# A change to a kernel

A Trainium2 kernel in raw Bass. Each change is traced through the code before it is run; then its result is given, and at the end why.

## The inputs

From the reference program:

~~~python
kernel_name = 'mk_metaformer_d2_conv_nchw128_r4_ab1854'
~~~

The reference program's inputs, by name, type and shape:

~~~text
x: float32 [2, 32, 64, 64]
L0_conv_e0b0c1: float32 [32, 32, 3, 3]
L0_conv_e0b0c2: float32 [32, 32, 3, 3]
L0_conv_e0b1c1: float32 [32, 32, 3, 3]
L0_conv_e0b1c2: float32 [32, 32, 3, 3]
L0_conv_e1b0c1: float32 [32, 32, 3, 3]
L0_conv_e1b0c2: float32 [32, 32, 3, 3]
L0_conv_e1b0ds: float32 [32, 32, 1, 1]
L0_conv_e1b1c1: float32 [32, 32, 3, 3]
L0_conv_e1b1c2: float32 [32, 32, 3, 3]
L0_conv_e2b0c1: float32 [32, 32, 3, 3]
L0_conv_e2b0c2: float32 [32, 32, 3, 3]
L0_conv_e2b0ds: float32 [32, 32, 1, 1]
L0_conv_e2b1c1: float32 [32, 32, 3, 3]
L0_conv_e2b1c2: float32 [32, 32, 3, 3]
L0_conv_dec0w: float32 [32, 32, 2, 2]
L0_conv_dec1w: float32 [32, 32, 2, 2]
L0_ffn_gate_w: float32 [16, 32]
L0_ffn_gate_b: float32 [16]
L0_ffn_weight1: float32 [16, 33, 128]
L0_ffn_weight2: float32 [16, 129, 32]
L1_conv_Wv: float32 [32, 32]
L1_conv_bv: float32 [32]
L1_conv_Wom: float32 [32, 108]
L1_conv_bom: float32 [108]
L1_conv_Wo: float32 [32, 32]
L1_conv_gamma: float32 [32]
L1_conv_beta: float32 [32]
L1_conv_Wc: float32 [32, 32]
L1_ffn_gate_w: float32 [16, 32]
L1_ffn_gate_b: float32 [16]
L1_ffn_weight1: float32 [16, 33, 128]
L1_ffn_weight2: float32 [16, 129, 32]
~~~

## The kernel

This version passes the check below. Parts that the changes do not touch are left out, as marked.

~~~python
import itertools
from contextlib import ExitStack
import numpy as np
import concourse.bass as bass
from concourse import mybir
F32 = mybir.dt.float32
I32 = mybir.dt.int32
ALU = mybir.AluOpType
ACT = mybir.ActivationFunctionType
AX_X = mybir.AxisListType.X
NI, C, HW = 2, 32, 64
R = 4
NY = HW // R
COLS = NI * NY * HW
BANK = 512
NQ = COLS // BANK
EXP, TOPK, HID = 16, 8, 128
TOK = 1024
LOW = -3.0e38
FAR = -1.0e30
G, K, CG = 4, 9, 8
TAPS = K * R * HW
XC, NXC, X0 = 10, 13, -65
NYP, YS0 = 64, -64
XP = XC // 2
TRI = 3 * R * HW
PROWS = 2 * NYP + HW
PCOLS = XC * NXC + HW
WB = HW + XC - 1
PLANE = PROWS * CG * PCOLS
TAPS_FULL = (9, 1, 4)
TAPS_TWO = (6, 2, 2)
LEAD = 2
ZERO = NI * G * PLANE // (128 * 4)
BN_S = float(1.0 / np.sqrt(1.0 + 0.001))
S1 = ["e0b0c1", "e0b0c2", "e0b1c1", "e0b1c2", "e1b0c2", "e1b1c1", "e1b1c2", "e2b0c2", "e2b1c1", "e2b1c2"]
S2 = ["e1b0c1", "e2b0c1"]
DS = ["e1b0ds", "e2b0ds"]
DEC = ["dec0w", "dec1w"]
RAW3 = (len(S1) + len(S2)) * 288
RAWN = RAW3 + 2 * 32 + 2 * 128
def columns(*sizes):
    at, out = 0, {}
    for name, n in sizes:
        out[name] = (at, at + n)
        at += n
    return out, at
CONST, NCONST = columns(
    ("ident", 128), ("chan_mean", 128), ("row_mean", 128), ("same_expert", 128), ("to_expert", 32),
    ("from_expert", 128), ("quarter", 4), ("parity", 2), ("rowsel", 4), ("colsel", 4), ("half", 4),
    ("eps6", 1), ("eps5", 1), ("tapoff", 1), ("ytab", 2 * NYP), ("xtab", XC * NXC),
    ("yabove", 2 * NYP), ("ybelow", 2 * NYP), ("xabove", XP * NXC), ("xbelow", XP * NXC), ("taprow", 3),
    ("fromend", XP * NXC), ("fromstart", XP * NXC), ("notx", 1), ("noty", 1),
    ("xlow", NXC), ("xhigh", NXC))
def constants():
    t = np.zeros((128, NCONST), np.float32)
    def put(name, a):
        lo, hi = CONST[name]
        t[:a.shape[0], lo:hi] = a
    p = np.arange(128)
    put("ident", np.eye(128))
    put("chan_mean", (p[:, None] // 32 == p[None] // 32) / 32.0)
    put("row_mean", (p[:, None] % 32 == p[None] % 32) / 4.0)
    n, q, e = p // 64, p // 16 % 4, p % 16
    same = (n[:, None] == n[None]) & (e[:, None] == e[None])
    put("same_expert", same)
    m = np.arange(32)
    put("to_expert", (n[:, None] == m[None] // 16) & (e[:, None] == m[None] % 16))
    put("from_expert", (m[:, None] // 16 == n[None]) & (m[:, None] % 16 == e[None]))
    put("quarter", q[:, None] == np.arange(4)[None])
    put("parity", q[:, None] % 2 == np.arange(2)[None])
    put("rowsel", p[:, None] // 32 == np.arange(4)[None])
    put("colsel", p[:, None] // 8 % 4 == np.arange(4)[None])
    put("half", np.tile(np.eye(2).reshape(1, 4), (128, 1)))
    put("eps6", np.full((128, 1), 1e-6))
    put("eps5", np.full((128, 1), 1e-5))
    j = np.arange(108) % 27
    k = j % 9
    put("tapoff", np.where(j < 9, k % 3 - 1, np.where(j < 18, k // 3 - 1, 0))[:, None])
    ys = YS0 + np.arange(2 * NYP)
    xs = X0 + np.arange(XC * NXC)
    put("ytab", np.tile(-ys, (128, 1)))
    put("xtab", np.tile(-xs, (128, 1)))
    sp, xp = np.concatenate([ys[0::2], ys[1::2]]), xs[::2]
    put("yabove", np.tile(-sp - 1, (9, 1)))
    put("ybelow", np.tile(sp - 1, (9, 1)))
    put("xabove", np.tile(-xp - 2, (9, 1)))
    put("xbelow", np.tile(xp - 1, (9, 1)))
# ... lines 89 to 92 left out
    put("fromend", np.tile(XP - np.arange(XP * NXC) % XP, (128, 1)))
    put("fromstart", np.tile(np.arange(XP * NXC) % XP + 1, (128, 1)))
    put("xlow", np.tile(-(xs[::XC] + XC), (128, 1)))
    put("xhigh", np.tile(xs[::XC] - 1, (128, 1)))
    return t
def metaformer_kernel(nc, x, convw, gate_w, gate_b, w1, w2, w2b, wv, bv, wom, bom, wo, gamma, beta,
                      wct, consts, out, taps=None):
    with ExitStack() as ctx:
        def sb(name, shape, dt=F32):
            return ctx.enter_context(nc.sbuf_tensor(name, shape, dt))
        def sem(name):
            return ctx.enter_context(nc.semaphore(name))
        planes = nc.dram_tensor("planes", [NI * G * PLANE], F32, kind="Internal").ap()
        om_dram = nc.dram_tensor("om_dram", [108, NI, NY, R * HW], F32, kind="Internal").ap()
        smp_dram = nc.dram_tensor("smp_dram", [NI * G * NY, R * CG * HW], F32, kind="Internal").ap()
        short_dram = nc.dram_tensor("short_dram", [128, COLS], F32, kind="Internal").ap()
        X = sb("X", [128, COLS])
# ... lines 110 to 121 left out
        def area(at, n):
            return arena[:, at:at + n]
        def const(name, parts=128):
            lo, hi = CONST[name]
            return cst[0:parts, lo:hi]
        ident = const("ident")
        raw1 = area(43360, 96).rearrange("p (w c) -> p w c", w=3)
        Wom_r = area(43456, 108)
        raw = area(0, RAWN)
        Tw = area(3776, 3840)
        Sw = area(7616, 1536)
        Ew = area(9152, 512)
        Dw = area(30736, 1024)
        A = [area(10176 + i * 2376, 2376).rearrange("p (n y x) -> p n y x", n=NI, y=NY + 2) for i in range(3)]
        B = [area(26000 + i * 680, 680).rearrange("p (n y x) -> p n y x", n=NI, y=10) for i in range(3)]
        D = [area(28040 + i * 216, 216).rearrange("p (n y x) -> p n y x", n=NI, y=6) for i in range(3)]
        up = area(28688, 2048)
        XCt = area(19200, COLS)
        SQ = area(21248, COLS)
        U = area(23296, COLS)
        W1s = area(31760, 2048)[0:33, :].rearrange("p (e h) -> p e h", e=EXP)
        W2s = area(33808, 512).rearrange("p (e o) -> p e o", e=EXP)
        W2b = area(34320, 16)[0:32, :]
        gb = area(34336, 1)
        graw = area(34338, 16)
        Gw = area(34354, 256).rearrange("p (r h j) -> p r h j", r=R, h=2)
        Gh = area(34610, 64).rearrange("p (h j) -> p h j", h=2)
        LG = area(34680, 1032)
        LGr = area(35712, 1032)
        Ee = area(36744, 1024)
        E2 = area(37768, 1024)
        Pm = area(38792, 1024)
        XTs = area(39816, 2048).rearrange("p (j m) -> p j m", j=16)
        PTs = area(41864, 1024).rearrange("p (j m) -> p j m", j=8)
        FX = area(42888, 470)
        OMs = area(6912, 8192)[0:108, :].rearrange("p (n y r x) -> p n y r x", n=NI, y=NY, r=R)
        VAL = area(15104, COLS)
        T2 = area(17152, COLS)
        SMP = area(25344, COLS)
        SHT = area(27392, COLS)
# ... lines 162 to 175 left out
        NACT = XP * NXC + 3
# ... lines 177 to 180 left out
        kinds = area(36580, 4)[0:NYP, :].rearrange("p (i h) -> p i h", i=2)
        packed = area(36586, NXC)[0:NYP, :]
        rng_cmp = area(36740, 2 * (NXC + NYP))[0:1, :]
        packed_i = packed_i_sb[:, :]
        zeros = area(36744, ZERO)
        zero_bank = area(43264, BANK)
        psA = ctx.enter_context(nc.psum_tensor("psA", [128, COLS], F32))
        psW = ctx.enter_context(nc.psum_tensor("psW", [128, 2, BANK], F32))
        T0 = ctx.enter_context(nc.psum_tensor("T0", [128, BANK], F32))
        T1 = ctx.enter_context(nc.psum_tensor("T1", [128, BANK], F32))
        x_in, cst_in, raw_in, small_in = sem("x_in"), sem("cst_in"), sem("raw_in"), sem("small_in")
        ffn_in = sem("ffn_in")
        zeroed, planes_zero = sem("zeroed"), sem("planes_zero")
        borders = sem("borders")
        w_zero, w_ready, t_ready = sem("w_zero"), sem("w_ready"), sem("t_ready")
        bd_ready = sem("bd_ready")
        ln_mean, ln_cent, ln_sq, ln_var = sem("ln_mean"), sem("ln_cent"), sem("ln_sq"), sem("ln_var")
        ln_std, ln_rstd, ln_out = sem("ln_std"), sem("ln_rstd"), sem("ln_out")
        conv_sum, evac_act, evac_dve, conv_res = sem("conv_sum"), sem("evac_act"), sem("evac_dve"), sem("conv_res")
        up_sum, up_relu, up_mix = sem("up_sum"), sem("up_relu"), sem("up_mix")
        x_upd = sem("x_upd")
        f_gw, f_xt, f_xts, f_lg, f_lgs = sem("f_gw"), sem("f_xt"), sem("f_xts"), sem("f_lg"), sem("f_lgs")
        f_top, f_ex, f_cand, f_ct, f_pack = sem("f_top"), sem("f_ex"), sem("f_cand"), sem("f_ct"), sem("f_pack")
        f_back, f_msk, f_max, f_rest = sem("f_back"), sem("f_msk"), sem("f_max"), sem("f_rest")
        f_exp, f_exp2, f_den, f_rden, f_dif, f_p = (sem("f_exp"), sem("f_exp2"), sem("f_den"), sem("f_rden"),
                                                    sem("f_dif"), sem("f_p"))
        f_pt, f_pts, f_pool, f_pooled = sem("f_pt"), sem("f_pts"), sem("f_pool"), sem("f_pooled")
        f_h, f_gelu, f_o, f_ob, f_ot, f_obs, f_y = (sem("f_h"), sem("f_gelu"), sem("f_o"), sem("f_ob"),
                                                    sem("f_ot"), sem("f_obs"), sem("f_y"))
        f_one = sem("f_one")
        d_val, d_vals, d_vst, d_om, d_oma, d_omv, d_omst, d_dxy = (
            sem("d_val"), sem("d_vals"), sem("d_vst"), sem("d_om"), sem("d_oma"), sem("d_omv"), sem("d_omst"),
            sem("d_dxy"))
        d_short, d_ext, d_all, d_rng, d_cmp = sem("d_short"), sem("d_ext"), sem("d_all"), sem("d_rng"), sem("d_cmp")
        d_kext, d_tr, d_reach, d_act, d_words, words_in = (sem("d_kext"), sem("d_tr"), sem("d_reach"), sem("d_act"),
                                                           sem("d_words"), sem("words_in"))
        hat_abs, hx_ready, hx_free, ay_ready, ay_free = (
# ... lines 218 to 229 left out
        def bank(t, q):
            return t[:, q * BANK:(q + 1) * BANK]
        def inner(t, n, y0, ny, step=1, dx=0, w=None, r0=0, r1=128):
            w = w or t.shape[3] - 2
            nn = slice(0, NI) if n is None else slice(n, n + 1)
            return t[r0:r1, nn, y0:y0 + (ny - 1) * step + 1:step, dx:dx + (w - 1) * step + 1:step]
        CONVS = [("e0b0c1", A[0], A[1], None, None, 64), ("e0b0c2", A[1], A[2], A[0], None, 64),
# ... lines 237 to 241 left out
        CHUNKS = []
        counts = {"act": 0, "dve": 0}
        FIRST_CHUNK = []
# ... lines 245 to 250 left out
        def chunk_out(eng, j):
            _, _, who, n = CHUNKS[j]
            eng.wait_ge(evac_act if who == "act" else evac_dve, n)
        def source_chunks(i, q):
            if i == 0:
                return None
            n = FIRST_CHUNK[i] - FIRST_CHUNK[i - 1]
            return FIRST_CHUNK[i - 1] + ((1 if q < 2 else 3) if n == NQ and CONVS[i][5] == 64 else n - 1)
        def chunk_view(size, q):
            return (q // 2, q % 2 * 8, 8) if size == 64 else (None, 0, size // R)
        def psum_view(j, size):
            n, y0, ny = chunk_view(size, CHUNKS[j][1])
            cols = (1 if n is not None else NI) * ny * size
            return bank(psA, j % NQ)[:, 0:cols].rearrange(
                "p (n y x) -> p n y x", n=1 if n is not None else NI, y=ny)
        T3 = Tw.rearrange("p (v k m) -> p v k m", v=len(S1), k=3)
# ... lines 267 to 269 left out
        raw3 = raw[:, 0:RAW3].rearrange("p (v k e o) -> p v k e o", v=12, k=3, e=3)
# ... lines 271 to 273 left out
        OM_ACT = 12
        OM_OUT = [("act" if k % 2 == 0 or k >= 8 else "dve", k // 2 + 1 if k < 8 else k - 3) for k in range(R * NQ)]
        def om_bank(k):
            return [psW[:, 0], psW[:, 1], T0, T1][k % 4][0:108, :].rearrange("p (y x) -> p y x", x=HW)
        def om_rows(k):
            q, r = divmod(k, R)
            return OMs[:, q // 2, q % 2 * 8:q % 2 * 8 + 8, r, :]
# ... lines 281 to 303 left out
        def load_ffn(sp, f):
            if f == 1:
                sp.wait_ge(d_smp, 2 * NQ)
            sp.dma_start(W1s, w1[f].rearrange("e d h -> d e h")).then_inc(ffn_in, 16)
            sp.dma_start(W2s, w2[f, :, 0:HID].rearrange("e h o -> h e o")).then_inc(ffn_in, 16)
            sp.dma_start(W2b, w2b[f]).then_inc(ffn_in, 16)
            sp.dma_start(gb, bass.AP(gate_b.tensor, f * EXP, [[0, 8], [1, EXP], [1, 1]])).then_inc(ffn_in, 16)
            for r in range(R):
                sp.dma_start(graw[32 * r:32 * r + 32, :], gate_w[f]).then_inc(ffn_in, 16)
        FFN_IN = 16 * (4 + R)
# ... lines 314 to 325 left out
                def others(iy0):
                    with eng.Fori(iy0, yhi) as iy:
                        body(cx, iy, nch, eng.snap(pairs))
                        eng.reg_add(pairs, pairs, 1)
# ... lines 330 to 339 left out
        def load_word(eng, word_reg, cx, iy):
            eng.reg_load(word_reg, words[0:1, bass.ds(iy * NXC + cx, 1)])
            return eng.snap(word_reg)
        def hold(eng, value, lo, hi):
            reg = eng.alloc_register(f"held{next(held)}")
            eng.reg_mov(reg, value)
            return eng.snap(reg, min_val=lo, max_val=hi)
        held = itertools.count()
        def row_fields(eng, w, h):
            b = 8 * h
            return (hold(eng, (w >> b) & 7, 0, XP - 1), hold(eng, (w >> (b + 3)) & 7, 1, XP),
                    hold(eng, (w >> (b + 6)) & 1, 0, 1), hold(eng, ((w >> (b + 7)) & 1) * TRI, 0, TRI))
        def by_kind(eng, full, run):
            with eng.If(full > 0):
                run(TAPS_FULL)
                eng.nop()
            with eng.If(full < 1):
                run(TAPS_TWO)
                eng.nop()
        def counters(eng, names=("pairs_run", "chunks_run")):
            regs = []
            for name in names:
                reg = eng.alloc_register(name)
                eng.reg_mov(reg, 0)
                regs.append(reg)
            return regs
        @block.sync
        def _(sp):
            sp.dma_start(cst[:, :], consts).then_inc(cst_in, 16)
            for n in range(NI):
                for r in range(R):
                    src = bass.AP(x.tensor, n * C * HW * HW + r * HW, [[HW * HW, C], [R * HW, NY], [1, HW]])
                    sp.dma_start(X[32 * r:32 * r + 32, n * 1024:(n + 1) * 1024].rearrange(
                        "p (y x) -> p y x", x=HW), src).then_inc(x_in, 16)
            for r in range(R):
                rows = slice(32 * r, 32 * r + 32)
# ... lines 376 to 388 left out
            for l in range(2):
# ... lines 390 to 396 left out
                def load_bands(cx, iy, nch, done):
                    for h in range(2):
                        sp.wait_ge(v_free[h], done + 1)
                        for ng in range(NI * G):
                            src = bass.AP(planes.tensor, (iy * 2 + h) * (CG * PCOLS) + cx * XC + ng * PLANE,
                                          [[R * CG * PCOLS, NY], [PCOLS, R * CG], [1, WB]])
                            sp.dma_start(Vt[16 * ng:16 * ng + 16, h], src).then_inc(v_loaded[h], 16)
                walk(sp, pairs, chunks, load_bands)
                sp.wait_ge(d_smp, NQ * (l + 1))
                sp.dma_start(smp_dram, SMP).then_inc(d_smst, 16)
                sp.wait_ge(d_smst, 16 * (l + 1))
                for ng in range(NI * G):
                    n, g = divmod(ng, G)
                    src = bass.AP(smp_dram.tensor, ng * NY * 2048, [[HW, 32], [2048, NY], [1, HW]])
                    sp.dma_start(VAL[32 * g:32 * g + 32, n * 1024:(n + 1) * 1024].rearrange(
                        "p (y x) -> p y x", x=HW), src).then_inc(d_smld, 16)
                if l == 1:
                    sp.dma_start(SHT, short_dram).then_inc(d_shld, 16)
# ... lines 415 to 425 left out
        def _(pool):
            for r in range(R):
                pool.dma_start(raw[32 * r:32 * r + 32, :], convw).then_inc(raw_in, 16)
            pool.memset(Tw, 0.0).then_inc(w_zero, 1)
            pool.memset(area(7616, 2048), 0.0).then_inc(w_zero, 1)
            pool.memset(Dw, 0.0).then_inc(w_zero, 1)
            pool.wait_ge(w_zero, 3)
            pool.wait_ge(raw_in, 16 * R)
            made = [0]
            def copy(dst, src):
                if made[0]:
                    pool.wait_ge(w_ready, made[0])
                pool.tensor_copy(dst, src).then_inc(w_ready, 1)
                made[0] += 1
            for ro in range(R):
# ... lines 441 to 479 left out
                        def run(kind):
                            _, _, fold = kind
                            with pool.Fori(lo, hi):
                                n = pool.snap(shifts)
                                pool.wait_ge(ay_middle, done * 2 + (h + 1))
                                for i in range(2):
                                    pool.wait_ge(p_part, n + (LEAD + i + 1))
                                    pool.wait_ge(p_ready, n + (LEAD + i))
                                    a, b = (Pt[:, i, o * 256:(o + fold) * 256] for o in (0, fold))
                                    pool.tensor_tensor(a, a, b, ALU.add).then_inc(p_ready, 1)
                                pool.reg_add(shifts, shifts, 2)
                        by_kind(pool, full, run)
                walk(pool, pairs, chunks, folds)
            pool.wait_ge(planes_zero, 16)
        W_ALL = 22 + 4 + 2 * R
        def banded_act(act):
            act.wait_ge(w_zero, 1)
            act.wait_ge(raw_in, 16 * R)
            for r in range(R):
                lo, hi = max(r - 1, 0), min(r + 2, R)
                src = raw3[32 * r:32 * r + 32, 0:len(S1), :, lo - r + 1:hi - r + 1, :]
                act.activation(T3[32 * r:32 * r + 32, :, :, 32 * lo:32 * hi].rearrange("p v k m -> p (v k) m"),
                               src.rearrange("p v k e o -> p (v k) (e o)"), ACT.Copy).then_inc(t_ready, 1)
        def ln_pe(pe, i, src, ready):
            for q in range(NQ):
                ready(pe, q)
                pe.matmul(bank(psA, q), const("chan_mean"), bank(src, q), start=True, stop=True)\
                    .then_inc(ln_mean, 1)
            for q in range(NQ):
                pe.wait_ge(ln_sq, NQ * i + q + 1)
                pe.matmul(bank(psA, q), const("chan_mean"), bank(SQ, q), start=True, stop=True)\
                    .then_inc(ln_var, 1)
        def ln_act(act, i, eps):
            for q in range(NQ):
                act.wait_ge(ln_cent, NQ * i + q + 1)
                act.activation(bank(SQ, q), bank(XCt, q), ACT.Square).then_inc(ln_sq, 1)
            for q in range(NQ):
                act.wait_ge(ln_var, NQ * i + q + 1)
                act.activation(bank(SQ, q), bank(psA, q), ACT.Sqrt, bias=const(eps)).then_inc(ln_std, 1)
        def ln_dve(dve, i, src, ready, dst):
            for q in range(NQ):
                ready(dve, q)
                dve.wait_ge(ln_mean, NQ * i + q + 1)
                dve.tensor_tensor(bank(XCt, q), bank(src, q), bank(psA, q), ALU.subtract).then_inc(ln_cent, 1)
            for q in range(NQ):
                dve.wait_ge(ln_std, NQ * i + q + 1)
                dve.reciprocal(bank(SQ, q), bank(SQ, q)).then_inc(ln_rstd, 1)
                dve.wait_ge(ln_rstd, NQ * i + q + 1)
                o, a, b = dst(q), bank(XCt, q), bank(SQ, q)
                if len(o.shape) == 3:
                    a, b = (t.rearrange("p (y x) -> p y x", x=HW) for t in (a, b))
                dve.tensor_tensor(o, a, b, ALU.mult).then_inc(ln_out, 1)
        def x_loaded(eng, q):
            if q == 0:
                eng.wait_ge(x_in, 16 * NI * R)
        def x_updated(stage):
            return lambda eng, q: eng.wait_ge(x_upd, NQ * stage + q + 1)
        def unet_pe(pe):
            pe.wait_ge(t_ready, R)
            pe.wait_ge(raw_in, 16 * R)
            pe.wait_ge(borders, 18)
            for j, (i, q, _, _) in enumerate(CHUNKS):
                name, src, _, _, ds_src, size = CONVS[i]
                if i == 0:
                    pe.wait_ge(ln_out, 2 if q < 2 else 4)
                else:
                    chunk_out(pe, source_chunks(i, q))
# ... lines 547 to 568 left out
                else:
# ... lines 570 to 575 left out
                    for k in range(3):
                        mm = pe.matmul(ps[0:32], raw3[96:128, len(S1) + v, k, 2, :],
                                       inner(src, n, 0, ny, 2, k, size, r0=96), start=False, stop=True,
                                       skip_group_check=True, tile_position=(96, 0))
                mm.then_inc(conv_sum, 1)
            chunk_out(pe, len(CHUNKS) - 1)
            for h in range(2):
                for l in range(2):
                    o = bank(psA, 0).rearrange("p (n y a x b) -> p n y a x b", n=NI, y=4, a=2, b=2)[:, :, :, h, :, l]
                    for n in range(NI):
                        mm = pe.matmul(o[:, n], D3[:, 0, h, l, :], inner(D[2], n, 1, 4, 1, 1)[:, 0],
                                       start=True, stop=True, skip_group_check=True)
            mm.then_inc(up_sum, 1)
            pe.wait_ge(up_mix, 1)
            for q in range(NQ):
                n, half = divmod(q, 2)
                for h in range(2):
                    for l in range(2):
                        o = bank(psA, q).rearrange("p (y a x b) -> p y a x b", y=4, a=2, b=2)[:, :, h, :, l]
                        mm = pe.matmul(o, D3[:, 1, h, l, :], inner(B[0], n, 1 + 4 * half, 4, 1, 1)[:, 0],
                                       start=True, stop=True, skip_group_check=True)
                mm.then_inc(up_sum, 1)
        def unet_act(act):
            for j, (i, q, who, _) in enumerate(CHUNKS):
# ... lines 600 to 606 left out
            act.wait_ge(up_sum, 1)
            act.activation(bank(up, 0), bank(psA, 0), ACT.Relu, scale=BN_S * BN_S).then_inc(up_relu, 1)
            for q in range(NQ):
                act.wait_ge(up_sum, q + 2)
                if q == 0:
                    act.wait_ge(up_mix, 1)
                act.activation(bank(up, q), bank(psA, q), ACT.Relu, scale=BN_S * BN_S).then_inc(up_relu, 1)
        def unet_dve(dve):
            done = 0
            for j, (i, q, who, _) in enumerate(CHUNKS):
                if who != "dve":
                    continue
                _, _, dst, res, _, size = CONVS[i]
                n, y0, ny = chunk_view(size, q)
                o, rr, ps = inner(dst, n, y0 + 1, ny, 1, 1), inner(res, n, y0 + 1, ny, 1, 1), psum_view(j, size)
                dve.wait_ge(conv_sum, j + 1)
                if i == 1:
                    dve.wait_ge(ln_out, NQ)
                if done:
                    dve.wait_ge(evac_dve, done)
                if size < 64:
                    chunk_out(dve, FIRST_CHUNK[i] - 2)
                for m in range(o.shape[1]):
                    ins = dve.scalar_tensor_tensor(out=o[:, m], in0=ps[:, m], scalar=BN_S, in1=rr[:, m],
                                                   op0=ALU.mult, op1=ALU.add)
                ins.then_inc(conv_res, 1)
                done += 1
                dve.wait_ge(conv_res, done)
                dve.tensor_scalar(o, o, 0.0, None, ALU.max).then_inc(evac_dve, 1)
            dve.wait_ge(evac_dve, done)
            dve.wait_ge(up_relu, 1)
            for n in range(NI):
                o = inner(B[0], n, 1, 8, 1, 1)[:, 0]
                ins = dve.scalar_tensor_tensor(
                    out=o, in0=inner(B[2], n, 1, 8, 1, 1)[:, 0], scalar=BN_S,
                    in1=bank(up, 0)[:, n * 256:(n + 1) * 256].rearrange("p (y x) -> p y x", x=32),
                    op0=ALU.mult, op1=ALU.add)
            ins.then_inc(up_mix, 1)
            for q in range(NQ):
                n, half = divmod(q, 2)
                u3 = bank(up, q).rearrange("p (y x) -> p y x", x=HW)
                dve.wait_ge(up_relu, q + 2)
                dve.scalar_tensor_tensor(out=u3, in0=inner(A[0], n, 1 + 8 * half, 8, 1, 1)[:, 0], scalar=BN_S,
                                         in1=u3, op0=ALU.mult, op1=ALU.add).then_inc(up_mix, 1)
                dve.wait_ge(up_mix, q + 2)
                dve.tensor_tensor(bank(X, q), bank(X, q), bank(up, q), ALU.add).then_inc(x_upd, 1)
# ... lines 653 to 668 left out
        OB = FX[:, 396:460].rearrange("p (h o) -> p h o", h=2)
        def ffn_pe(pe, f):
            for j in range(16):
                pe.wait_ge(ln_out, NQ * (1 if f == 0 else 3) + j // 4 + 1)
                mm = pe.transpose(psA[:, 128 * j:128 * j + 128], U[:, 128 * j:128 * j + 128], ident)
                if j % 4 == 3:
                    mm.then_inc(f_xt, 1)
            pe.wait_ge(f_gw, 2 * f + 2)
            for b in range(2):
                for pr in range(4):
                    for r in range(R):
                        for h in range(2):
# ... lines 681 to 683 left out
                            mm = pe.matmul(o, Gw[:, r, h, :],
                                           U[:, at:at + 128].rearrange("p (y x) -> p y x", x=HW),
                                           start=r == 0 and h == 0, stop=r == 3 and h == 1,
                                           skip_group_check=True, tile_position=(0, 32 * pr))
                mm.then_inc(f_lg, 1)
            pe.wait_ge(f_ex, f + 1)
            pe.matmul(T0[0:32, 0:32], const("to_expert"), spread, start=True, stop=True).then_inc(f_cand, 1)
            pe.wait_ge(f_pack, 2 * f + 2)
            pe.matmul(T1[:, 0:33], const("from_expert", 32), pack, start=True, stop=True).then_inc(f_back, 1)
            pe.wait_ge(f_exp, f + 1)
            pe.matmul(T0[:, 0:1], const("same_expert"), esum, start=True, stop=True).then_inc(f_den, 1)
            for j in range(8):
                pe.wait_ge(f_p, 2 * f + j // 4 + 1)
                mm = pe.transpose(psW[:, j // 4, 128 * (j % 4):128 * (j % 4) + 128], Pm[:, 128 * j:128 * j + 128],
                                  ident)
                if j % 4 == 3:
                    mm.then_inc(f_pt, 1)
            pe.wait_ge(f_xts, NQ * (f + 1))
            pe.wait_ge(f_pts, 2 * (f + 1))
            for n in range(NI):
                for quarter in range(4):
                    for b in range(2):
                        for r in range(R):
                            at = n * 64 + quarter * 16
                            mm = pe.matmul(T1[0:32, n * 16:n * 16 + 16],
# ... lines 709 to 711 left out
                                           skip_group_check=True)
            mm.then_inc(f_pool, 1)
            pe.wait_ge(f_pooled, f + 1)
            for e in range(EXP):
                mm = pe.matmul(T0[:, 2 * e:2 * e + 2], W1s[:, e, :], pooled[:, e:e + 17:16], start=True, stop=True,
                               skip_group_check=True)
            mm.then_inc(f_h, 1)
            pe.wait_ge(f_gelu, f + 1)
            for e in range(EXP):
                mm = pe.matmul(T1[0:32, 2 * e:2 * e + 2], W2s[:, e, :], hid[:, 2 * e:2 * e + 2], start=True,
                               stop=True, skip_group_check=True)
            mm.then_inc(f_o, 1)
            pe.wait_ge(f_ob, f + 1)
            pe.transpose(T0[:, 0:32], oexp, ident[0:32, 0:32]).then_inc(f_ot, 1)
            pe.wait_ge(f_obs, f + 1)
            for q in range(NQ):
                for h in range(2):
                    for r in range(R):
                        o = psA[32 * r:32 * r + 32, q * BANK + h * 256:q * BANK + h * 256 + 256]
                        mm = pe.matmul(o.rearrange("p (b t) -> p b t", b=2), OB[32 * q:32 * q + 32, h, :],
                                       Pm[32 * q:32 * q + 32, :].rearrange("p (b r t) -> p b r t", b=2, r=R)[:, :, r],
                                       start=True, stop=True, skip_group_check=True,
                                       tile_position=(32 * q, 32 * r))
                mm.then_inc(f_y, 1)
        def ffn_act(act, f):
            if f == 0:
# ... lines 738 to 742 left out
            act.wait_ge(f_max, f + 1)
            act.activation(Ee, LG[:, 0:TOK], ACT.Exp, bias=nmax, accum_out=esum).then_inc(f_exp, 1)
            act.wait_ge(f_rest, f + 1)
            act.activation(E2, LGr[:, 0:TOK], ACT.Exp, bias=nmax).then_inc(f_exp2, 1)
            for b in range(2):
                act.wait_ge(f_pt, 2 * f + b + 1)
                act.activation(PTs[:, 4 * b:4 * b + 4, :].rearrange("p j m -> p (j m)"), psW[:, b, :], ACT.Copy)\
                    .then_inc(f_pts, 1)
            act.wait_ge(f_h, f + 1)
            act.activation(hid, T0[:, 0:32], ACT.Gelu).then_inc(f_gelu, 1)
        def ffn_dve(dve, f):
            if f == 0:
# ... lines 755 to 767 left out
            for b in range(2):
                dve.wait_ge(f_lg, 2 * f + b + 1)
                dve.tensor_scalar(LG[:, b * BANK:(b + 1) * BANK], psW[:, b, :], gb, None, ALU.add).then_inc(f_lgs, 1)
            dve.wait_ge(f_lgs, 2 * f + 2)
            dve.wait_ge(f_one, 2 * f + 2)
# ... lines 773 to 778 left out
            dve.wait_ge(f_cand, f + 1)
            dve.tensor_copy(cand, T0[0:32, 0:32]).then_inc(f_ct, 1)
            dve.wait_ge(f_ct, 3 * f + 1)
            dve.max(best, cand).then_inc(f_ct, 1)
# ... lines 783 to 787 left out
            dve.wait_ge(f_back, f + 1)
            dve.tensor_scalar(nmax, T1[:, 32:33], -1.0, None, ALU.mult).then_inc(f_max, 1)
            dve.tensor_tensor(picked.rearrange("p (q j) -> p q j", q=4),
                              T1[:, 0:32].rearrange("p (q j) -> p q j", q=4),
# ... lines 792 to 802 left out
            dve.wait_ge(f_den, f + 1)
            dve.reciprocal(rden, T0[:, 0:1]).then_inc(f_rden, 1)
            dve.wait_ge(f_exp2, f + 1)
            for b in range(2):
# ... lines 807 to 878 left out
            def add_values(n, i):
                pe.wait_ge(m_ready, n + (LEAD + i + 1))
                for q in range(NQ):
                    mm = pe.matmul(bank(psA, q), ident, bank(Mt[:, i % 2], q), start=False, stop=True,
                                   skip_group_check=True)
                mm.then_inc(acc_sum, 1)
# ... lines 885 to 888 left out
                    def run(kind):
                        _, _, left = kind
                        with pe.Fori(lo, hi):
                            n = pe.snap(shifts)
                            for i in range(2):
                                pe.wait_ge(p_ready, n + (LEAD + i + 1))
                                for k in range(left):
                                    mm = pe.matmul(psW[:, i, 0:256], ident, Pt[:, i, k * 256:(k + 1) * 256],
                                                   start=k == 0, stop=k == left - 1, skip_group_check=True)
                                mm.then_inc(w_sum, 1)
                                add_values(n, i - 1)
                            pe.reg_add(shifts, shifts, 2)
# ... lines 901 to 916 left out
        def dcn_act(act, l, pairs, chunks, abses, start_pair, word_reg):
# ... lines 918 to 933 left out
            def hat(dst, src, shift, done):
                act.activation(dst, src, ACT.Abs, bias=shift).then_inc(hat_abs, 1)
                act.wait_ge(hat_abs, act.snap(abses) + 1)
                act.reg_add(abses, abses, 1)
                act.activation(dst, dst, ACT.Relu, bias=1.0, scale=-1.0).then_inc(done, 1)
            def row_hat(iy, h, done):
                act.wait_ge(ay_free, done * 2 + (h + 1))
                hat(ay[:, h, :], dy, const("ytab")[:, bass.ds(iy * 2 + h, 1)], ay_ready)
# ... lines 942 to 954 left out
            def row_hats(cx, iy, nch, done):
                for h in range(2):
                    row_hat(iy, h, done)
            walk(act, pairs, chunks, row_hats, first=first_hats)
            act.wait_ge(d_varm, l + 1)
            act.wait_ge(d_dev, 3 * l + 3)
            act.activation(small[:, 11:12], T1[:, 0:1], ACT.Sqrt, bias=const("eps5")).then_inc(d_std, 1)
            act.wait_ge(d_sc, 4 * l + 4)
            for q in range(NQ):
# ... lines 964 to 969 left out
        OWN_STEPS = 37
        def dcn_dve(dve, l, pairs, chunks, shifts, column, turn, word_reg):
# ... lines 972 to 998 left out
            def step(ins):
                ins.then_inc(d_cmp, 1)
                own[0] += 1
            def settle():
                dve.wait_ge(d_cmp, OWN_STEPS * l + own[0])
# ... lines 1004 to 1017 left out
            dve.wait_ge(d_kext, 2 * (l + 1))
            dve.tensor_scalar(small[:, 0:2], ext, const("notx"), None, ALU.add).then_inc(d_ext, 1)
            dve.tensor_scalar(small[:, 2:4], ext, const("noty"), None, ALU.add).then_inc(d_ext, 1)
            dve.wait_ge(d_tr, l + 1)
            step(dve.tensor_copy(ext_g, T0[0:9, 0:16].rearrange("p (i g) -> p i g", i=4)))
# ... lines 1023 to 1100 left out
            def product(h, c, n, i, hats, off, kind):
                taps, fold, _ = kind
                w = taps * R * HW
                dve.wait_ge(hx_ready, hats + (i + 1))
                dve.wait_ge(w_sum, n + (LEAD + i - 1))
                dve.tensor_tensor(Pt[:, i, 0:w], ay[:, h, bass.ds(off, w)] if taps < K else ay[:, h, :],
                                  hxs[:, bass.ds(c * TAPS + off if taps < K else c * TAPS, w)],
                                  ALU.mult).then_inc(p_mult, 1)
                dve.wait_ge(p_mult, n + (LEAD + i + 1))
                a, b = (Pt[:, i, o * 256:(o + fold) * 256] for o in (taps - 2 * fold, taps - fold))
                dve.tensor_tensor(a, a, b, ALU.add).then_inc(p_part, 1)
            def weigh(h, c, n, i):
                dve.wait_ge(w_sum, n + (LEAD + i + 1))
                dve.wait_ge(acc_sum, n + (LEAD + i - 1))
                w = psW[:, i % 2, 0:256].rearrange("p (r o x) -> p r o x", r=R, o=1)
                dve.tensor_tensor(Mt[:, i % 2].rearrange("p (r c x) -> p r c x", r=R, c=CG),
                                  Vt[:, h, :, bass.ds(c, HW)].rearrange("p (r c) x -> p r c x", r=R),
                                  w.broadcast_to([128, R, CG, HW]), ALU.mult).then_inc(m_ready, 1)
            def find_start(cx, iy):
                dve.reg_mov(turn, ((load_word(dve, word_reg, cx, iy) & 7) * -1 + XP) & 7)
            def hats_before(nch, jp):
                return hold(dve, nch * XC + ((dve.snap(turn) + jp) % XP) * 2, 0, 1 << 20)
# ... lines 1123 to 1160 left out
            def chunk_done():
                dve.wait_ge(p_mult, dve.snap(shifts) + LEAD)
                dve.sem_inc(hx_free, 1)
# ... lines 1164 to 1168 left out
            for q in range(NQ):
                dve.tensor_copy(bank(SMP, q), bank(psA, q)).then_inc(d_smp, 1)
            for q in range(NQ):
                dve.wait_ge(d_wo, NQ * l + q + 1)
                dve.bn_stats(stats[:, q, :], bank(psA, q)).then_inc(d_st, 1)
            dve.wait_ge(d_st, NQ * (l + 1))
            dve.bn_aggr(small[:, 8:10], stats[:, :, :]).then_inc(d_agg, 1)
            dve.wait_ge(d_mean, l + 1)
            dve.tensor_tensor(small[:, 12:13], small[:, 8:9], T0[:, 0:1], ALU.subtract).then_inc(d_dev, 1)
            dve.wait_ge(d_dev, 3 * l + 1)
            dve.tensor_tensor(small[:, 12:13], small[:, 12:13], small[:, 12:13], ALU.mult).then_inc(d_dev, 1)
# ... lines 1180 to 1182 left out
            dve.wait_ge(d_std, l + 1)
            dve.reciprocal(small[:, 13:14], small[:, 11:12]).then_inc(d_sc, 1)
            dve.wait_ge(d_sc, 4 * l + 1)
            dve.tensor_tensor(small[:, 13:14], small[:, 13:14], vecs[:, 1:2], ALU.mult).then_inc(d_sc, 1)
            dve.wait_ge(d_sc, 4 * l + 2)
            dve.tensor_tensor(small[:, 15:16], T0[:, 0:1], small[:, 13:14], ALU.mult).then_inc(d_sc, 1)
            dve.wait_ge(d_sc, 4 * l + 3)
            dve.tensor_tensor(small[:, 14:15], vecs[:, 2:3], small[:, 15:16], ALU.subtract).then_inc(d_sc, 1)
            if l == 1:
# ... lines 1192 to 1195 left out
                for q in range(NQ):
                    dve.wait_ge(d_wc, q + 1)
                    dve.tensor_tensor(bank(X, q), bank(X, q), bank(psA, q), ALU.add).then_inc(x_upd, 1)
        LN_FOR = [(0, x_loaded, "eps6"), (1, x_updated(0), "eps5"), (2, x_updated(1), "eps6"),
                  (3, x_updated(2), "eps5")]
        @block.tensor
        def _(pe):
            pe.wait_ge(cst_in, 16)
            pairs, chunks, shifts, word_reg = counters(pe, ("pairs_run", "chunks_run", "shifts_run", "word"))
            ln_pe(pe, 0, X, x_loaded)
            unet_pe(pe)
            ln_pe(pe, 1, X, x_updated(0))
            ffn_pe(pe, 0)
            ln_pe(pe, 2, X, x_updated(1))
            for l in range(2):
                dcn_pe(pe, l, pairs, chunks, shifts, word_reg)
            ln_pe(pe, 3, X, x_updated(2))
            ffn_pe(pe, 1)
# ... lines 1214 to 1219 left out
            ln_act(act, 0, "eps6")
            unet_act(act)
            ln_act(act, 1, "eps5")
            ffn_act(act, 0)
            ln_act(act, 2, "eps6")
            for l in range(2):
                dcn_act(act, l, pairs, chunks, abses, start_pair, word_reg)
            ln_act(act, 3, "eps5")
            ffn_act(act, 1)
        @block.vector
        def _(dve):
            dve.wait_ge(cst_in, 16)
            pairs, chunks, shifts, column, turn, word_reg = counters(
                dve, ("pairs_run", "chunks_run", "shifts_run", "last_column", "turn", "word"))
            for t in A + B + D:
                ny, w = t.shape[2], t.shape[3]
                dve.memset(t[:, :, 0:ny:ny - 1, :], 0.0).then_inc(borders, 1)
                dve.memset(t[:, :, 1:ny - 1, 0:w:w - 1], 0.0).then_inc(borders, 1)
            ln_dve(dve, 0, X, x_loaded,
                   lambda q: inner(A[0], q // 2, 1 + q % 2 * 8, 8, 1, 1)[:, 0])
            unet_dve(dve)
            ln_dve(dve, 1, X, x_updated(0), lambda q: bank(U, q))
            ffn_dve(dve, 0)
            ln_dve(dve, 2, X, x_updated(1), lambda q: bank(U, q))
            for l in range(2):
                dcn_dve(dve, l, pairs, chunks, shifts, column, turn, word_reg)
            ln_dve(dve, 3, X, x_updated(2), lambda q: bank(U, q))
            ffn_dve(dve, 1)
def prepare(inputs):
    def a(name):
        return np.asarray(inputs[name])
    w3 = np.stack([a("L0_conv_" + n) for n in S1 + S2])
    w3 = w3.transpose(2, 0, 4, 3, 1)[:, :, :, ::-1, :].reshape(C, RAW3)
    ds = np.stack([a("L0_conv_" + n)[:, :, 0, 0] for n in DS]).transpose(2, 0, 1).reshape(C, 64)
    dec = np.stack([a("L0_conv_" + n) for n in DEC]).transpose(1, 0, 4, 3, 2).reshape(C, 256)
    wom = a("L1_conv_Wom").reshape(C, G, 27)
    bom = a("L1_conv_bom").reshape(1, G, 27)
    def planes(t):
        off = t[:, :, 0:18].reshape(-1, G, K, 2).transpose(0, 1, 3, 2).reshape(-1, G, 18)
        return np.concatenate([off, t[:, :, 18:27]], axis=2).reshape(-1, 108)
# ... lines 1260 to 1278 left out
def kernel(**inputs):
    import concourse.bacc as _bacc
    from concourse.bass_utils import run_bass_kernel_spmd as _run
    nc = _bacc.Bacc("TRN2", target_bir_lowering=False, num_devices=1)
    arrays, args = {}, []
    for name, a in prepare(inputs).items():
        arrays[f"in_{name}"] = a
        args.append(nc.dram_tensor(f"in_{name}", a.shape, mybir.dt.from_np(a.dtype), kind="ExternalInput").ap())
    out = nc.dram_tensor("out_x", (NI, C, HW, HW), F32, kind="ExternalOutput").ap()
    metaformer_kernel(nc, *args, out)
    return _run(nc, [arrays], core_ids=[0]).results[0]["out_x"]
~~~

## The check

Each version is built for the chip and then run in the instruction-level simulator with its race detector on. The run must end, and the outputs must be finite and agree with the reference within bounds. A version can fail by a data race, a semaphore race, a deadlock, NaN or inf, wrong values, a read of memory that it has not written, or a refusal by the build. The simulator fills memory that was never written with NaN and refuses most reads of bytes that still belong to an earlier tile.

## Change 1, to the kernel above

~~~diff
--- before.py
+++ after.py
@@ -46,7 +46,7 @@
         at += n
     return out, at
 CONST, NCONST = columns(
-    ("ident", 128), ("chan_mean", 128), ("row_mean", 128), ("same_expert", 128), ("to_expert", 32),
+    ("ident", 128), ("chan_mean", 128), ("chan_mean4", 4), ("row_mean", 128), ("same_expert", 128), ("to_expert", 32),
     ("from_expert", 128), ("quarter", 4), ("parity", 2), ("rowsel", 4), ("colsel", 4), ("half", 4),
     ("eps6", 1), ("eps5", 1), ("tapoff", 1), ("ytab", 2 * NYP), ("xtab", XC * NXC),
     ("yabove", 2 * NYP), ("ybelow", 2 * NYP), ("xabove", XP * NXC), ("xbelow", XP * NXC), ("taprow", 3),
@@ -60,6 +60,7 @@
     p = np.arange(128)
     put("ident", np.eye(128))
     put("chan_mean", (p[:, None] // 32 == p[None] // 32) / 32.0)
+    put("chan_mean4", (p[:, None] // 32 == np.arange(4)[None]) / 32.0)
     put("row_mean", (p[:, None] % 32 == p[None] % 32) / 4.0)
     n, q, e = p // 64, p // 16 % 4, p % 16
     same = (n[:, None] == n[None]) & (e[:, None] == e[None])
@@ -139,6 +140,8 @@
         XCt = area(19200, COLS)
         SQ = area(21248, COLS)
         U = area(23296, COLS)
+        ln_sd = area(25400, 64)
+        ln_rs = area(25464, 64)
         W1s = area(31760, 2048)[0:33, :].rearrange("p (e h) -> p e h", e=EXP)
         W2s = area(33808, 512).rearrange("p (e o) -> p e o", e=EXP)
         W2b = area(34320, 16)[0:32, :]
@@ -196,6 +199,7 @@
         bd_ready = sem("bd_ready")
         ln_mean, ln_cent, ln_sq, ln_var = sem("ln_mean"), sem("ln_cent"), sem("ln_sq"), sem("ln_var")
         ln_std, ln_rstd, ln_out = sem("ln_std"), sem("ln_rstd"), sem("ln_out")
+        ln_wide, ln_spread = sem("ln_wide"), sem("ln_spread")
         conv_sum, evac_act, evac_dve, conv_res = sem("conv_sum"), sem("evac_act"), sem("evac_dve"), sem("conv_res")
         up_sum, up_relu, up_mix = sem("up_sum"), sem("up_relu"), sem("up_mix")
         x_upd = sem("x_upd")
@@ -495,11 +499,20 @@
         def banded_act(act):
             act.wait_ge(w_zero, 1)
             act.wait_ge(raw_in, 16 * R)
-            for r in range(R):
+            for r in (0, 3):
                 lo, hi = max(r - 1, 0), min(r + 2, R)
                 src = raw3[32 * r:32 * r + 32, 0:len(S1), :, lo - r + 1:hi - r + 1, :]
                 act.activation(T3[32 * r:32 * r + 32, :, :, 32 * lo:32 * hi].rearrange("p v k m -> p (v k) m"),
                                src.rearrange("p v k e o -> p (v k) (e o)"), ACT.Copy).then_inc(t_ready, 1)
+        def banded_dve(dve):
+            dve.wait_ge(w_zero, 1)
+            dve.wait_ge(raw_in, 16 * R)
+            for r in (1, 2):
+                src = raw3[32 * r:32 * r + 32, 0:len(S1), :, 0:3, :]
+                dve.tensor_copy(T3[32 * r:32 * r + 32, :, :, 32 * r - 32:32 * r + 64].rearrange(
+                    "p v k m -> p (v k) m"), src.rearrange("p v k e o -> p (v k) (e o)")).then_inc(t_ready, 1)
+        def ln_bank(q):
+            return [psW[:, 0], psW[:, 1], T0, T1][q]
         def ln_pe(pe, i, src, ready):
             for q in range(NQ):
                 ready(pe, q)
@@ -507,15 +520,24 @@
                     .then_inc(ln_mean, 1)
             for q in range(NQ):
                 pe.wait_ge(ln_sq, NQ * i + q + 1)
-                pe.matmul(bank(psA, q), const("chan_mean"), bank(SQ, q), start=True, stop=True)\
-                    .then_inc(ln_var, 1)
+                for m in range(4 * q, 4 * q + 4):
+                    mm = pe.matmul(ln_bank(q)[:, 4 * (m % 4):4 * (m % 4) + 4], SQ[:, 128 * m:128 * m + 128], const("chan_mean4"),
+                                   start=True, stop=True, skip_group_check=True)
+                mm.then_inc(ln_var, 1)
+            for q in range(NQ):
+                pe.wait_ge(ln_spread, NQ * i + q + 1)
+                for m in range(4 * q, 4 * q + 4):
+                    mm = pe.matmul(psA[:, 128 * m:128 * m + 128],
+                                   SQ[:, 128 * m:128 * m + 128], ident, start=True, stop=True, skip_group_check=True)
+                mm.then_inc(ln_wide, 1)
         def ln_act(act, i, eps):
             for q in range(NQ):
                 act.wait_ge(ln_cent, NQ * i + q + 1)
                 act.activation(bank(SQ, q), bank(XCt, q), ACT.Square).then_inc(ln_sq, 1)
             for q in range(NQ):
                 act.wait_ge(ln_var, NQ * i + q + 1)
-                act.activation(bank(SQ, q), bank(psA, q), ACT.Sqrt, bias=const(eps)).then_inc(ln_std, 1)
+                act.activation(ln_sd[:, 16 * q:16 * q + 16], ln_bank(q)[:, 0:16], ACT.Sqrt, bias=const(eps))\
+                    .then_inc(ln_std, 1)
         def ln_dve(dve, i, src, ready, dst):
             for q in range(NQ):
                 ready(dve, q)
@@ -523,9 +545,14 @@
                 dve.tensor_tensor(bank(XCt, q), bank(src, q), bank(psA, q), ALU.subtract).then_inc(ln_cent, 1)
             for q in range(NQ):
                 dve.wait_ge(ln_std, NQ * i + q + 1)
-                dve.reciprocal(bank(SQ, q), bank(SQ, q)).then_inc(ln_rstd, 1)
+                dve.reciprocal(ln_rs[:, 16 * q:16 * q + 16], ln_sd[:, 16 * q:16 * q + 16]).then_inc(ln_rstd, 1)
                 dve.wait_ge(ln_rstd, NQ * i + q + 1)
-                o, a, b = dst(q), bank(XCt, q), bank(SQ, q)
+                dve.tensor_copy(bank(SQ, q).rearrange("p (m c) -> p m c", c=C),
+                                ln_rs[:, 16 * q:16 * q + 16].rearrange("p (m c) -> p m c", c=1).broadcast_to(
+                                    [128, 16, C])).then_inc(ln_spread, 1)
+            for q in range(NQ):
+                dve.wait_ge(ln_wide, NQ * i + q + 1)
+                o, a, b = dst(q), bank(XCt, q), bank(psA, q)
                 if len(o.shape) == 3:
                     a, b = (t.rearrange("p (y x) -> p y x", x=HW) for t in (a, b))
                 dve.tensor_tensor(o, a, b, ALU.mult).then_inc(ln_out, 1)
@@ -1235,6 +1262,7 @@
                 ny, w = t.shape[2], t.shape[3]
                 dve.memset(t[:, :, 0:ny:ny - 1, :], 0.0).then_inc(borders, 1)
                 dve.memset(t[:, :, 1:ny - 1, 0:w:w - 1], 0.0).then_inc(borders, 1)
+            banded_dve(dve)
             ln_dve(dve, 0, X, x_loaded,
                    lambda q: inner(A[0], q // 2, 1 + q % 2 * 8, 8, 1, 1)[:, 0])
             unet_dve(dve)
~~~

### Trace

1. The diff, in order.
- `CONST` gains `("chan_mean4", 4)`, and `constants()` fills it. Later offsets move by 4 columns.
- `ln_sd` is arena 25400..25464 and `ln_rs` is 25464..25528.
- Semaphores `ln_wide` and `ln_spread` are added.
- `banded_act` keeps r = 0 and 3. `banded_dve` takes r = 1 and 2 and also raises `t_ready`.
- `ln_bank(q)` is psW[:,0], psW[:,1], T0, T1.
- `ln_pe`: variance goes to `ln_bank(q)` as [128,4] pieces, and a third loop writes psA from SQ and ident.
- `ln_act`: Sqrt goes from `ln_bank(q)[:, 0:16]` to `ln_sd`.
- `ln_dve`: reciprocal on 16 columns, a broadcast copy into SQ, then a separate output loop that reads psA.
- `banded_dve(dve)` is called after the border memsets.

2. Constants. `put("chan_mean4", ...)` has shape [128,4] with 1/32 where p//32 equals the column. Every other constant is taken by name through `CONST[name]`, so the shift reaches the printed readers. The tile `cst` is allocated in left-out lines; its size is not guessed at. Growth is 16 bytes per partition. `pe.wait_ge(cst_in, 16)` precedes the first read.

3. Arithmetic of the variance. For m in 4q..4q+3, the stationary operand is SQ[:,128m:128m+128] and the moving operand is [128,4]. The result is out[pixel, r] = sum over the 32 channels of group r, divided by 32. It lands in columns 4*(m%4)..+4: for q=0, m=0 gives 0:4 and m=3 gives 12:16; for q=3, m=12 gives 0:4 of T1 again. The Sqrt reads exactly 0:16, all written. Each piece has start=True and nothing accumulates, so clearing the bank's bits does not touch the data of the earlier pieces, as the Trainium skill's PSUM page states.

4. Arithmetic of the spread. Bank q of SQ has 512 columns viewed as 16 by 32, while `ln_rs` gives 16 values broadcast by 32. So SQ[pixel, 512q + 128*mm + 32*r + c] = rs[pixel, 4*mm + r]. The ident matmul transposes each block: psA[32r+c, 128m+pixel] = rs for that pixel and row group. X holds partition 32r+c, so the factor meets the right element of XCt. eps is added per pixel by `const(eps)`, a [128,1] bias, before the root. The values match the old ones up to rounding.

5. Could the copy into SQ overtake the variance matmuls that read SQ? `mm.then_inc(ln_var, 1)` sits on the last of four, and matmuls complete in program order. ACT waits `ln_var` 4i+q+1, raises `ln_std`, and DVE waits `ln_std` 4i+q+1. Closed for q=0, the middle and q=3.

6. DVE same-engine dependencies. The reciprocal raises `ln_rstd`, and the copy waits 4i+q+1 before reading `ln_rs`. The copy raises `ln_spread`, which PE awaits before reading that SQ bank. `ln_wide` returns to DVE before psA is read. Values at i=0: 1..4; at i=3: 13..16. Each has one incrementing engine. No cycle exists: PE finishes all variance groups before waiting for spread, and DVE finishes all four spreads with inputs only from `ln_std`.

7. psA reuse inside one norm. The mean in bank q was read by the subtract, which raises `ln_cent`; ACT squares, PE waits `ln_sq`, and the later wide write comes after that. While DVE multiplies from bank q, PE may write bank q+1. Those are different banks, hence no collision.

8. Is psA released after its reader moved from ACT to DVE? `unet_pe` has `pe.wait_ge(ln_out, 2 if q < 2 else 4)`. Chunks 0 and 1 write banks 0 and 1 after two outputs, and chunks 2 and 3 after four, given first-layer q equal to j; `ln_out` is raised by the multiply that reads the bank. In `ffn_pe`, transpose j waits 4*(1 or 3)+j//4+1 before writing bank j//4. The `dcn_pe` entry is left out. Consuming U bank q needs the same `ln_out`, but its exact wait is not visible.

9. The new tenants psW, T0, T1. Norm 0 is their first printed use. Norm 1 follows the unet, which uses psA in its printed lines. Before norm 2, `ffn_pe` waited `f_pts` for psW, `f_obs` for T0 and `f_ob` for T1. Before norm 3, T1[:,0:1] was read by the Sqrt that raises `d_std`, and T0[:,0:1] by the DVE op that raises `d_sc`; both precede the final `x_upd` increments that `x_updated(2)` awaits.
Leaving a norm, every `ln_std` precedes the first `ln_out`, since DVE's middle loop ends first. ACT has therefore finished all four banks before FFN matmuls start.

10. has_written bits. The four start=True matmuls per psA bank leave bits set only on the last 128 columns, where one wide matmul set all 512. Does anything accumulate over that? FFN transposes never need old data and its output matmuls use start=True. The first conv and sampling matmuls are left out. Nothing printed adds onto a normalization result.

11. Arena placement. U ends at 25344 and B begins at 26000, so 25400..25528 lies between them. SMP (25344..27392) overlaps, but only in the deformable stage. Norm 2 finishes with these tiles before DVE copies SMP. For norm 3, the SMP store is followed by `sp.wait_ge(d_smst, 16 * (l + 1))`, then loads of VAL that feed the output and `x_upd`. Tiles of lines 162 to 175 are left out. In norm 0 the neighbours raw, Tw, Sw, A, XCt, SQ and U do not touch the range.
Next-norm reuse: ACT rewrites `ln_sd` only after a chain through DVE's `ln_out` and `x_upd`; SQ is squared anew only after DVE had awaited `ln_wide`.

12. Banded copies. r=1: the old lo=0, hi=3 give source 0:3 and destination 0:96; new 32*1-32=0 and 32*1+64=96. r=2: 32:128 in both. DVE waits `w_zero` 1, raised by the Tw memset first in Pool's stream, and the full `raw_in` 64. PE waits `t_ready` R = 4, the total of 2 ACT and 2 DVE increments, so mixed order cannot satisfy it early. The partition ranges are disjoint, and Pool's printed start does not wait for DVE, so no cycle forms.

13. Legality. Outputs into PSUM are fp32 and at most 128 columns. Every new DVE op has at most one PSUM tensor input: the output multiply reads XCt from SBUF and psA. The broadcast copy is SBUF to SBUF with equal shapes [128,16,32]. PE never reads PSUM.

14. Weighing. No printed fault was found. The riskiest new access is DVE's read of psA bank q in the output loop, against the following writer. `pe.wait_ge(ln_out, 2 if q < 2 else 4)` and the FFN's `ln_out` wait close it. Some risk remains in unseen arena tiles and the left-out deformable entry. The forecast is that the version passes.

Verdict before the run: it passes the check (chance of passing: 87 in 100).

### Result

The version passed the check.

## Why change 1 passed

A near version failed with a data race:

~~~text
PsumBankConflict: PSUM bank conflict (core 0): Activation READ(T0) and the earlier PE WRITE(T0) both use PSUM bank 6, partitions 0-31, and nothing orders them: the earlier instruction is PE instruction #16 and engine Activation is only synchronized with PE instructions through #8.
Prior Instruction I-1155 :  PE Matmult out=[dt.float32@T0_set+44:[[512, 128], [1, 4]]] in=[dt.float32@cst_set+256:[[1502, 128], [1, 4]], dt.float32@arena_set+22656:[[47936, 128], [1, 128]]] start_tensor_calc=True stop_tensor_calc=True tile_size=(128, 128) tile_position=(0, 0)  update:S[ln_var]++1
[cut]
~~~

From that version to this one:

~~~diff
--- before.py
+++ after.py
@@ -512,4 +512,6 @@
                 dve.tensor_copy(T3[32 * r:32 * r + 32, :, :, 32 * r - 32:32 * r + 64].rearrange(
                     "p v k m -> p (v k) m"), src.rearrange("p v k e o -> p (v k) (e o)")).then_inc(t_ready, 1)
+        def ln_bank(q):
+            return [psW[:, 0], psW[:, 1], T0, T1][q]
         def ln_pe(pe, i, src, ready):
             for q in range(NQ):
@@ -520,5 +522,5 @@
                 pe.wait_ge(ln_sq, NQ * i + q + 1)
                 for m in range(4 * q, 4 * q + 4):
-                    mm = pe.matmul(T0[:, 4 * m:4 * m + 4], SQ[:, 128 * m:128 * m + 128], const("chan_mean4"),
+                    mm = pe.matmul(ln_bank(q)[:, 4 * (m % 4):4 * (m % 4) + 4], SQ[:, 128 * m:128 * m + 128], const("chan_mean4"),
                                    start=True, stop=True, skip_group_check=True)
                 mm.then_inc(ln_var, 1)
@@ -535,5 +537,5 @@
             for q in range(NQ):
                 act.wait_ge(ln_var, NQ * i + q + 1)
-                act.activation(ln_sd[:, 16 * q:16 * q + 16], T0[:, 16 * q:16 * q + 16], ACT.Sqrt, bias=const(eps))\
+                act.activation(ln_sd[:, 16 * q:16 * q + 16], ln_bank(q)[:, 0:16], ACT.Sqrt, bias=const(eps))\
                     .then_inc(ln_std, 1)
         def ln_dve(dve, i, src, ready, dst):
~~~

The likeliest break was inside one norm: ACT reads variance group q while PE already writes a later group. PE waits only for `ln_sq`, never for ACT's Sqrt, before its next variance matmuls. So disjoint columns do not help; with this pair left unordered, the banks must differ. `return [psW[:, 0], psW[:, 1], T0, T1][q]` gives each q its own bank, and `ln_var` 4i+q+1 orders each read after its own four writes.

The near version put all 16 pieces in T0. Its message names the write at T0+44, which is 4*11: m = 11, the last piece of q = 2. The stationary offset agrees: 22656 = 21248 + 128*11. PE instruction #16 is 4 mean matmuls plus 12 variance matmuls. ACT was synchronized through #8, which is 4 + 4, so the read is likely the q = 0 Sqrt of `T0[:, 0:16]`. Bytes never overlapped; bank 6 did.

The rule is in the message and in the Trainium skill's PSUM page: two engines on one bank and quadrant must be ordered whatever the columns. Before the change, `bank(psA, q)` also kept the four groups in separate banks.

On a chip. No chip run of this version is shown, and a pass in the simulator leaves that open.

The trace in hindsight. The forecast was right. The deciding point was nearly missed: step 1 lists the four banks, step 3 places q = 3 in T1, and step 5 closes only the SQ reuse. Step 7 makes the different-banks argument for psA alone, and step 9 treats psW, T0 and T1 only across stages. No step asks whether PE's next variance group meets ACT's Sqrt in one bank. Steps 2, 8, 10 and 11 rest partly on left-out lines: the `cst` size, the `dcn_pe` entry, the first matmuls of accumulations into psA, and further arena tiles. The pass settles those doubts for the checker.

To carry over. When a PSUM result is shrunk to a few columns and computed in groups, check that a later group's matmuls do not share a bank and quadrant with another engine's unordered read of an earlier group, even in disjoint columns.
